# A change to a kernel

A Trainium2 kernel in raw Bass. Each change is traced through the code before it is run; then its result is given, and at the end why.

## The kernel

This version passes the check below. Parts that the changes do not touch are left out, as marked.

~~~python
from collections import namedtuple
from contextlib import ExitStack, contextmanager
import numpy as np
import concourse.bass as bass
import concourse.mybir as mybir
F32 = mybir.dt.float32
F32R = mybir.dt.float32r
BF16 = mybir.dt.bfloat16
I32 = mybir.dt.int32
U8 = mybir.dt.uint8
ALU = mybir.AluOpType
ACT = mybir.ActivationFunctionType
# ... lines 13 to 129 left out
def attention(nc, st, name, heads, hd, cross, w, bias=None, plus_one=False, mask=None, mask_dram=None,
# ... lines 131 to 172 left out
        for i, (kind, part) in enumerate(parts):
# ... lines 174 to 177 left out
    with ExitStack() as ctx:
# ... lines 179 to 213 left out
        sems = ["xcur_ready", "ctx_ready", "kern_ready", "side_ready", "side_copied0", "side_copied1", "q_rotated", "k_rotated", "rope_step",
                "q_spread", "scores_ready", "masked_ready", "max_ready", "exp_done", "probs_turned", "probsT_ready", "values_done",
                "rsum_ready", "rinv_ready", "o_ready", "mask_loaded", "mask_ready", "bd_loaded", "first_tap", "tap_done", "sm_ready",
                "pool_tap", "rows_dve", "summed", "x_summed", "bias_added"]
        with turns_of(nc, B // per_turn) as turn, stage_sems(nc, sems + NORM_SEMS, looped=B > per_turn) as s, nc.Block(no_gpsimd_drain=True) as block:
# ... lines 219 to 246 left out
            def _(sp):
                for j in range(per_turn):
# ... lines 249 to 253 left out
                    if bd is not None:
                        if j >= 2:
                            sp.wait_ge(s.masked_ready, (j - 1) * groups)
# ... lines 257 to 325 left out
            def _(pe):
# ... lines 327 to 365 left out
                def scores(n):
# ... lines 367 to 378 left out
                    if again >= 0:
                        if masked:
                            pe.wait_ge(s.masked_ready, again + 1)
# ... lines 382 to 497 left out
            def _(dve):
# ... lines 499 to 542 left out
                def maxima(n):
# ... lines 544 to 549 left out
                    if masked:
# ... lines 551 to 563 left out
                        dve.tensor_tensor(s_sb[:, n % 2], rows, m, ALU.add).then_inc(s.masked_ready, 1)
                        dve.wait_ge(s.masked_ready, n + 1)
# ... lines 566 to 608 left out
def quad_attention(nc, st, name, w, bias=None, plus_one=False, rope=None, mask_dram=None):
# ... lines 610 to 617 left out
    with ExitStack() as ctx:
# ... lines 619 to 642 left out
        sems = ["vals_set", "probs_set", "shift_set", "x_biased",
# ... lines 644 to 647 left out
                "k_stored0", "k_stored1", "q_stored0", "q_stored1", "k_loaded0", "k_loaded1", "k_loaded2", "q_loaded0", "q_loaded1", "q_loaded2", "mask_loaded0", "mask_loaded1", "mask_ready", "masked_ready"]
        with stage_sems(nc, sems + NORM_SEMS) as s, nc.Block(no_gpsimd_drain=True) as block:
# ... lines 650 to 832 left out
            def _(pe):
# ... lines 834 to 874 left out
                def scores(h):
# ... lines 876 to 889 left out
                    if h >= 2:
                        pe.wait_ge(s.exp_done if mask_dram is None else s.masked_ready, h - 1)
# ... lines 892 to 955 left out
            def _(act):
# ... lines 957 to 977 left out
                def exponentials(h):
                    n, a = divmod(h, 2)
                    act.wait_ge(s.max_ready if mask_dram is None else s.masked_ready, h + 1)
# ... lines 981 to 1014 left out
            def _(dve):
# ... lines 1016 to 1078 left out
                def maxima(h):
                    n, a = divmod(h, 2)
                    dve.wait_ge(s.scores_ready, h + 1)
                    if mask_dram is not None:
# ... lines 1083 to 1089 left out
                        for i in range(2):
# ... lines 1091 to 1093 left out
                            if i == 1:
                                last.then_inc(s.masked_ready, 1)
# ... lines 1096 to 1130 left out
                    if h < halves:
                        maxima(h)
                    if i == 0 and j > 0:
                        inverses(j - 1)
                    if i == 3 and j > 0:
                        outputs(j - 1)
                    if i == 6 and j > 0:
                        normalise_vector(dve, norm, s, j - 1)
                    for x in items[h][1]:
                        copy_out(x)
                    if 0 <= h - 1 < halves:
                        copy_turned(h - 1)
                    for x in items[h][2]:
                        copy_out(x)
def self_heads(nc, st, name, w, bias=None, mask=None, conv=None, xT=None, inner=None, between=None):
    H, HD = 16, 16
    G = PER_QUAD
    T_BANK, O_BANK, SIDE = 4, 6, 7
    HALF = B // 2
    AHEAD, STAGED = 2, 4
    xT = st.XT if xT is None else xT
    with ExitStack() as ctx:
        def sb(n, shape, dt=F32):
            return ctx.enter_context(nc.sbuf_tensor(f"{name}_{n}", shape, dt))
        norm = all_batches(nc, ctx, st, f"{name}_heads")
        q_pad = sb("q_pad", [P, 2, KT, B, S])
        kT = sb("kT", [P, KT, B, S])
        vals = sb("vals", [S, 2, KT * G, 2 * 2, HD])
        s_sb = sb("s_sb", [S, 3, G, S])
        probs = sb("probs", [S, 3, G, S])
        probsT = sb("probsT", [S, 2, G, G * S])
        nmax = sb("nmax", [S, 3, G])
        rsum, rinv = sb("rsum", [S, B, H]), sb("rinv", [S, B, H])
        rinv_wide = sb("rinv_wide", [S, 2, D])
        r_sb, o_norm = sb("r_sb", [P, 2, KT * S]), sb("o_norm", [P, 2, KT * S])
        if inner:
            norm.xnew = norm.resid
        staged = sb("staged", [S, STAGED, H // 2, REL]) if between else None
        bd = sb("bd", [S, 2, H, S]) if between else None
        kept = sb("kept", [S, 3, G, S + 2]) if conv else None
        taps = sb("taps", [S, 2, H * 3 * TAP_PITCH]) if conv else None
        sems = ["vals_set", "kept_set", "x_biased", "q_ready", "q_even_copied", "q_odd_copied", "k_ready", "k_copied", "v_ready", "v_copied",
                "scores_ready", "masked_ready", "exp_done", "turned", "even_copied", "odd_copied", "values_done",
                "inv_ready", "inv_widened", "inv_spread", "inv_copied", "o_ready", "y_added",
                "kept_ready", "conv_ready", "taps_loaded0", "taps_loaded1", "x_summed",
                "bd_ready", "bd_first_copied", "bd_second_copied", "bd_stored0", "bd_stored1", "bd_stored2", "bd_stored3", "bd_loaded0", "bd_loaded1"]
        with stage_sems(nc, sems + NORM_SEMS) as s, nc.Block(no_gpsimd_drain=True) as block:
            x_b = lambda j: st.X[:, j, :]
            head = lambda r, n: 8 * (n // 2) + 2 * r + n % 2
            score_bank = lambda r: st.ps[0:S, r, 0:G * S].rearrange("q (n k) -> q n k", n=G)
            turned_tile = lambda g: st.ps[0:S, T_BANK + g % 2, 0:G * S]
            o_tile = st.ps[:, O_BANK, 0:KT * S]
            side = st.ps[:, SIDE]
            side_order = []
            for j in range(B + 2):
                side_order += [("y", j - 2, 0)] if j >= 2 else []
                side_order += [("inv", j - 1, 0)] if 1 <= j <= B else []
                side_order += [("v", j + 1, 0)] if j + 1 < B else []
                side_order += [("k", 1, j)] if j < KT else []
                side_order += [("turn_x", j - 2, 0)] if j >= 2 else []
            order = slice(None, None, -1) if conv else slice(None)
            def front_bank(kind, half, part):
                if kind == "k" and half > 0 or kind == "v" and half > 0:
                    return SIDE
                return {"k": 4, "q": 6, "v": 0}[kind] + part if half == 0 else 4 + part
            before = dict(zip(side_order[1:], side_order[:-1]))
            def wait_side(pe, x):
                if x not in before:
                    pe.wait_ge(s.q_even_copied, KT)
                    pe.wait_ge(s.q_odd_copied, KT)
                    return
                kind, j, part = before[x]
                if kind == "k":
                    pe.wait_ge(s.k_copied, KT * j + part + 1)
                elif kind == "v":
                    pe.wait_ge(s.v_copied, j + 1)
                elif kind == "inv":
                    pe.wait_ge(s.inv_copied, j + 1)
                elif kind == "y":
                    pe.wait_ge(s.y_added, j + 1)
# ... lines 1211 to 1217 stand in the diff
                unit = part // 2
                if unit >= STAGED:
                    eng.wait_ge(bd_stored[unit % STAGED], 16 * (unit // STAGED))
            def load(sp, j):
                for unit in (2 * j, 2 * j + 1):
                    sp.wait_ge(bd_stored[unit % STAGED], 16 * (unit // STAGED + 1))
                if j >= 2:
                    sp.wait_ge(s.masked_ready, G * (j - 1))
                sp.dma_start(bd[:, j % 2], between.skewed(j)).then_inc(bd_loaded[j % 2], 16)
            if between:
                @block.sync
                def _(sp):
                    def store(j):
                        for unit in (2 * j, 2 * j + 1):
                            sp.wait_ge(s.bd_first_copied, 2 * unit + 2)
                            sp.wait_ge(s.bd_second_copied, 2 * unit + 2)
                            sp.dma_start(between.rows(j)[:, (unit % 2) * (H // 2):(unit % 2 + 1) * (H // 2), :], staged[:, unit % STAGED]).then_inc(bd_stored[unit % STAGED], 16)
                    for j in range(AHEAD):
                        store(j)
                    for j in range(AHEAD):
                        load(sp, j)
                    for j in range(AHEAD, B):
                        store(j)
                        load(sp, j)
            if conv:
                @block.sync
                def _(sp):
                    for j in range(B):
                        if j >= 2:
                            sp.wait_ge(s.conv_ready, G * (j - 1))
                        sp.dma_start(taps[:, j % 2, :], conv.windows(j)).then_inc((s.taps_loaded0, s.taps_loaded1)[j % 2], 16)
            @block.gpsimd
            def _(pool):
                if conv:
                    pool.memset(kept[:], 0.0).then_inc(s.kept_set, 1)
                pool.memset(vals[:], 0.0).then_inc(s.vals_set, 1)
                if bias is not None:
                    for j in range(B):
                        pool.tensor_tensor(norm.resid[:, j, :], x_b(j), bias, ALU.add).then_inc(s.x_biased, 1)
                for j in range(B):
                    pool.wait_ge(s.inv_ready, j + 1)
                    if j >= 2:
                        pool.wait_ge(s.inv_spread, j - 1)
                    pool.tensor_copy(rinv_wide[:, j % 2, :].rearrange("q (h d) -> q h d", d=HD),
                                     rinv[:, j, :].unsqueeze(2).to_broadcast([S, H, HD])).then_inc(s.inv_widened, 1)
                    rstd_pool(pool, norm, s, j)
                    if inner:
                        pool.tensor_tensor(x_b(j), norm.resid[:, j, :], x_b(j), ALU.add).then_inc(s.x_summed, 1)
                        if j == B - 1:
                            pool.wait_ge(s.x_summed, j + 1)
            @block.tensor
            def _(pe):
                def project(kind, j, part):
                    bank = front_bank(kind, j, part)
                    if kind in ("q", "k"):
                        for k in range(KT):
                            last = pe.matmul(st.ps[:, bank, 0:HALF * S], (w.q if kind == "q" else w.k)[:, k, part * P:(part + 1) * P],
                                             xT[:, k, j * HALF:(j + 1) * HALF, :], start=(k == 0), stop=(k == KT - 1))
                        last.then_inc(s.q_ready if kind == "q" else s.k_ready, 1)
                    else:
                        for k in range(KT):
                            last = pe.matmul(st.ps[0:S, bank, 0:D], xT[:, k, j, :], w.v[:, k, :], start=(k == 0), stop=(k == KT - 1))
                        last.then_inc(s.v_ready, 1)
                def on_the_side(kind, j, part=0):
                    wait_side(pe, (kind, j, part))
                    if kind in ("k", "v"):
                        project(kind, j, part)
                    elif kind == "inv":
                        pe.wait_ge(s.inv_widened, j + 1)
                        for m in range(KT):
                            last = pe.matmul(side[:, m * S:(m + 1) * S], rinv_wide[:, j % 2, m * P:(m + 1) * P], st.ident[0:S, 0:S], start=True, stop=True)
                        last.then_inc(s.inv_spread, 1)
                    elif kind == "y":
                        pe.wait_ge(s.o_ready, j + 1)
                        for m in range(KT):
                            last = pe.matmul(side[0:S, 0:D], o_norm[:, j % 2, m * S:(m + 1) * S], w.o[:, m, :], start=(m == 0), stop=(m == KT - 1))
                        last.then_inc(s.y_ready, 1)
                    else:
                        pe.wait_ge(s.xnew_ready, j + 1)
                        for k in range(KT):
                            last = pe.transpose(side[:, k * S:(k + 1) * S], norm.xnew[:, j, k * P:(k + 1) * P], st.ident[0:S, 0:S])
                        last.then_inc(s.xnew_turned, 1)
                def positions(part):
                    j, q = divmod(part, 4)
                    m = q // 2
                    if part % (4 * HALF) == 0:
# ... lines 1304 to 1312 stand in the diff
                    for par in range(2):
                        for i in range(2):
                            r = 2 * (q % 2) + i
                            group = slice(SLOT * r, SLOT * (r + 1))
                            last = pe.matmul(st.ps[0:S, bd_bank(part) + i, par * REL:(par + 1) * REL], q_pad[group, par, m, j, :], between.pT[group, m, :],
                                             start=True, stop=True, tile_position=(SLOT * r, 0))
                    last.then_inc(s.bd_ready, 1)
                def scores(j):
                    if between:
                        pe.wait_ge(s.bd_first_copied, min(4 * (j + AHEAD), 4 * B))
                        pe.wait_ge(s.bd_second_copied, min(4 * (j + AHEAD), 4 * B))
                    if j == 0:
                        pe.wait_ge(s.v_copied, 1)
                    if j % HALF == 0:
                        pe.wait_ge(s.k_copied, KT * (j // HALF + 1))
                        pe.wait_ge(s.q_even_copied, KT * (j // HALF + 1))
                        pe.wait_ge(s.q_odd_copied, KT * (j // HALF + 1))
                    if j > 0:
                        pe.wait_ge(s.masked_ready, G * j)
                    for n in range(G):
                        m, par = divmod(n, 2)
                        for r in range(G):
                            group = slice(SLOT * r, SLOT * (r + 1))
                            last = pe.matmul(score_bank(r)[:, n, :], q_pad[group, par, m, j, :], kT[group, m, j, :], start=True, stop=True,
                                             tile_position=(SLOT * r, 0))
                    last.then_inc(s.scores_ready, 1)
                def convolve(g):
                    j, r = divmod(g, G)
                    if r == 0:
                        pe.wait_ge((s.taps_loaded0, s.taps_loaded1)[j % 2], 16 * (j // 2 + 1))
                    pe.wait_ge(s.kept_ready, g + 1)
                    for n in range(G):
                        for c in range(3):
                            first = ((G * r + n) * 3 + c) * TAP_PITCH
                            last = pe.matmul(score_bank(r)[:, n, :], taps[:, j % 2, first:first + S], kept[:, g % 3, n, c:c + S],
                                             start=(c == 0), stop=(c == 2))
                    last.then_inc(s.conv_ready, 1)
                def turn(g):
                    pe.wait_ge(s.exp_done, g + 1)
                    if g < 2:
                        pe.wait_ge(s.q_even_copied, 2 * KT)
                        pe.wait_ge(s.q_odd_copied, 2 * KT)
                    else:
                        pe.wait_ge((s.even_copied, s.odd_copied)[g % 2], g // 2)
                    for n in range(G):
                        last = pe.transpose(turned_tile(g)[:, n * S:(n + 1) * S], probs[:, g % 3, n, :], st.ident[0:S, 0:S])
                    last.then_inc(s.turned, 1)
                def values(j):
                    pe.wait_ge(s.even_copied, 2 * j + 2)
                    pe.wait_ge(s.odd_copied, 2 * j + 2)
                    pe.wait_ge(s.v_copied, j + 1)
                    if j > 0:
                        pe.wait_ge(s.o_ready, j)
                    for n in range(G):
                        m, par = divmod(n, 2)
                        for r in range(G):
                            last = pe.matmul(st.ps[SLOT * r:SLOT * (r + 1), O_BANK, m * S:(m + 1) * S],
                                             vals[:, j % 2, m * G + r, 2 * par:2 * par + 2, :], probsT[:, j % 2, r, n * S:(n + 1) * S],
                                             start=(par == 0), stop=(par == 1), tile_position=(0, SLOT * r))
                    last.then_inc(s.values_done, 1)
                for part in range(KT):
                    project("k", 0, part)
                for part in range(KT):
                    project("q", 0, part)
                if between:
                    pe.wait_ge(s.k_copied, KT)
                    for part in range(4 * AHEAD):
                        positions(part)
                    pe.wait_ge(s.bd_first_copied, 4 * AHEAD)
                    pe.wait_ge(s.bd_second_copied, 4 * AHEAD)
                project("v", 0, 0)
                for j in range(B + 2):
                    if j == 0 or conv and j < B:
                        scores(j)
                    if j == 0:
                        for part in range(KT):
                            project("q", 1, part)
                    if 1 <= j <= B:
                        turn(G * j - 2)
                    if j >= 2:
                        on_the_side("y", j - 2)
                    if conv and j < B:
                        convolve(G * j)
                    if 1 <= j <= B:
                        turn(G * j - 1)
                    if conv and j < B:
                        convolve(G * j + 1)
# ... lines 1400 to 1423 stand in the diff
                        if conv:
                            convolve(G * j + 3)
                        turn(G * j + 1)
                    if j >= 2:
                        on_the_side("turn_x", j - 2)
            @block.scalar
            def _(act):
                def copy_q(j):
                    act.wait_ge(s.q_ready, KT * j + 2)
                    ps = st.ps[:, front_bank("q", j, 1), 0:HALF * S].rearrange("p (b t) -> p b t", t=S)
                    for par in range(2):
                        act.activation(q_pad[:, par, 1, j * HALF:(j + 1) * HALF, order], ps, ACT.Copy, scale=st.minus_quarter16[:, par:par + 1]).then_inc(s.q_odd_copied, 1)
                def copy_out(kind, j, part=0):
                    if kind == "k":
                        act.wait_ge(s.k_ready, KT * j + part + 1)
                        act.activation(kT[:, part, j * HALF:(j + 1) * HALF, :].rearrange("p b t -> p (b t)"),
                                       st.ps[:, front_bank("k", j, part), 0:HALF * S], ACT.Copy).then_inc(s.k_copied, 1)
                    elif kind == "inv":
                        act.wait_ge(s.inv_spread, j + 1)
                        act.activation(r_sb[:, j % 2, :], side[:, 0:KT * S], ACT.Copy).then_inc(s.inv_copied, 1)
                    else:
                        act.wait_ge(s.xnew_turned, j + 1)
                        act.activation(inner.turned[:, :, j, :] if inner else st.XT[:, :, j, :], side[:, 0:KT * S].rearrange("p (k t) -> p k t", k=KT), ACT.Copy).then_inc(s.x_stored, 1)
                def copy_positions(part):
                    act.wait_ge(s.bd_ready, part + 1)
                    wait_staged(act, part)
                    act.activation(staged_tile(part, 1), bd_tile(part, 1), ACT.Copy).then_inc(s.bd_second_copied, 1)
                def exponentials(g):
                    j, r = divmod(g, G)
                    act.wait_ge(s.masked_ready, g + 1)
                    if g >= 3:
                        act.wait_ge(s.turned, g - 2)
                    for n in range(G):
                        hd = head(r, n)
                        last = act.activation(probs[:, g % 3, n, :], s_sb[:, g % 3, n, :], ACT.Exp, scale=-1.0, bias=nmax[:, g % 3, n:n + 1],
                                              accum_out=rsum[:, j, hd:hd + 1])
                    last.then_inc(s.exp_done, 1)
                def copy_turned(g):
                    j, r = divmod(g, G)
                    act.wait_ge(s.turned, g + 1)
                    if j >= 2:
                        act.wait_ge(s.values_done, j - 1)
                    act.activation(probsT[:, j % 2, r, :], turned_tile(g), ACT.Copy).then_inc(s.odd_copied, 1)
                for part in range(KT):
                    copy_out("k", 0, part)
                copy_q(0)
                if between:
                    for part in range(4 * AHEAD):
                        copy_positions(part)
                for j in range(B + 2):
                    if conv and 1 <= j <= B:
                        exponentials(G * j - 1)
                    if not conv and j < B:
                        exponentials(G * j)
                    if 1 <= j <= B:
                        copy_turned(G * j - 1)
                    if j < B:
                        if conv:
                            exponentials(G * j)
                        else:
                            exponentials(G * j + 1)
# ... lines 1485 to 1505 stand in the diff
                        copy_out("turn_x", j - 2)
            @block.vector
            def _(dve):
                def copy_q(j):
                    dve.wait_ge(s.q_ready, KT * j + 1)
                    ps = st.ps[:, front_bank("q", j, 0), 0:HALF * S].rearrange("p (b t) -> p b t", t=S)
                    for par in range(2):
                        dve.tensor_scalar(q_pad[:, par, 0, j * HALF:(j + 1) * HALF, order], ps, st.minus_quarter16[:, par:par + 1], None, ALU.mult).then_inc(s.q_even_copied, 1)
                def copy_positions(part):
                    dve.wait_ge(s.bd_ready, part + 1)
                    wait_staged(dve, part)
                    dve.tensor_copy(staged_tile(part, 0), bd_tile(part, 0)).then_inc(s.bd_first_copied, 1)
                def copy_values(j):
                    dve.wait_ge(s.v_ready, j + 1)
                    if j == 0:
                        dve.wait_ge(s.vals_set, 1)
                    if j >= 2:
                        dve.wait_ge(s.values_done, j - 1)
                    heads = lambda t: t.rearrange("k (g c d) -> k g c d", c=2, d=HD)
                    dve.tensor_copy(vals[:, j % 2, :, 0:4:3, :], heads(st.ps[0:S, front_bank("v", j, 0), 0:D])).then_inc(s.v_copied, 1)
                def keep(g):
                    j, r = divmod(g, G)
                    dve.wait_ge(s.scores_ready, j + 1)
                    if g == 0:
                        dve.wait_ge(s.kept_set, 1)
                    if g >= 3:
                        dve.wait_ge(s.conv_ready, g - 2)
                    dve.tensor_tensor(kept[:, g % 3, :, 1:S + 1], score_bank(r), conv.keep.unsqueeze(1).to_broadcast([S, G, S]), ALU.mult).then_inc(s.kept_ready, 1)
                def maxima(g):
                    j, r = divmod(g, G)
                    if conv:
                        dve.wait_ge(s.conv_ready, g + 1)
                    else:
                        dve.wait_ge(s.scores_ready, j + 1)
                    if g >= 3:
                        dve.wait_ge(s.exp_done, g - 2)
                    if between and r == 0:
                        dve.wait_ge(bd_loaded[j % 2], 16 * (j // 2 + 1))
                    for n in range(G):
                        if between:
                            add = bd[:, j % 2, head(r, n), :]
                        else:
                            add = conv.mask if conv else mask
                        last = dve.tensor_tensor_reduce(s_sb[:, g % 3, n, :], score_bank(r)[:, n, :], add, 1.0, -3 * MASKED,
                                                        ALU.add, ALU.min, nmax[:, g % 3, n:n + 1])
                    last.then_inc(s.masked_ready, 1)
                def copy_turned(g):
                    j, r = divmod(g, G)
                    dve.wait_ge(s.turned, g + 1)
                    if j >= 2:
                        dve.wait_ge(s.values_done, j - 1)
                    dve.tensor_copy(probsT[:, j % 2, r, :], turned_tile(g)).then_inc(s.even_copied, 1)
                def inverses(j):
                    dve.wait_ge(s.exp_done, G * (j + 1))
                    dve.reciprocal(rinv[:, j, :], rsum[:, j, :]).then_inc(s.inv_ready, 1)
                def outputs(j):
                    dve.wait_ge(s.values_done, j + 1)
                    dve.wait_ge(s.inv_copied, j + 1)
                    dve.tensor_tensor(o_norm[:, j % 2, :], o_tile, r_sb[:, j % 2, :], ALU.mult).then_inc(s.o_ready, 1)
                def add_output(j):
                    dve.wait_ge(s.y_ready, j + 1)
                    if bias is not None:
                        dve.wait_ge(s.x_biased, j + 1)
                    dve.tensor_tensor(norm.resid[:, j, :], side[0:S, 0:D], x_b(j) if bias is None else norm.resid[:, j, :], ALU.add).then_inc(s.y_added, 1)
                    dve.wait_ge(s.y_added, j + 1)
                    norm_stats_vector(dve, norm, s, j)
                copy_q(0)
                if between:
                    for part in range(4 * AHEAD):
                        copy_positions(part)
                copy_values(0)
                for j in range(B + 2):
                    if j < B:
                        if conv:
                            keep(G * j)
                            keep(G * j + 1)
                        else:
                            maxima(G * j)
                    if j == 0:
                        copy_q(1)
                    if 1 <= j <= B:
                        inverses(j - 1)
                        copy_turned(G * j - 2)
                    if j < B:
                        maxima(G * j + (0 if conv else 1))
                        if conv:
                            keep(G * j + 2)
# ... lines 1593 to 1604 stand in the diff
                    if j >= 2:
                        if inner:
                            dve.wait_ge(s.x_summed, j - 1)
                        normalise_vector(dve, norm, s, j - 2, *((inner.gain, inner.shift) if inner else ()))
                    if j < B:
                        maxima(G * j + (2 if conv else 3))
                    if conv and 1 <= j <= B:
                        outputs(j - 1)
# ... lines 1613 to 1623 stand in the diff
                        outputs(j - 1)
def wide_heads(nc, st, name, w, bias):
    H, HD, PAIRS, T = 16, 64, 8, 3
    rows = [min(KROWS, KEYS - t * KROWS) for t in range(T)]
    T_BANK, O_BANK, SIDE, SIDES = 2, 4, 5, 3
    K_RING = 4
    PER_HALF = PAIRS // 2
    VW = PER_HALF * P
    pairs = B * PAIRS
    halves = 2 * B
    items = {p: [[], [], []] for p in range(-3, pairs + 2 * PAIRS)}
    for half in range(1, halves):
        for t in range(T):
            items[PER_HALF * half - 2 + t][1].append(("v", half, t))
    for jj in range(1, B // 2):
        for g in range(PER_HALF):
            items[PAIRS * (2 * jj - 1) + 2 * g + 2][2].append(("q", jj, g))
    for j in range(B):
        items[PAIRS * (j + 1) + 5][2].append(("y", j, 0))
        items[PAIRS * (j + 1) + 7][2].append(("turn_x", j, 0))
    last_slot = max(p for p in items if any(items[p]))
    front = [("q", 0, g) for g in range(PER_HALF)] + [("v", 0, t) for t in range(T)]
    side_order = front + [x for p in range(last_slot + 1) for part in items[p] for x in part]
    place = {x: c for c, x in enumerate(side_order)}
    side_bank = lambda x: SIDE + place[x] % SIDES
    with ExitStack() as ctx:
        def sb(n, shape, dt=F32):
            return ctx.enter_context(nc.sbuf_tensor(f"{name}_{n}", shape, dt))
        norm = all_batches(nc, ctx, st, f"{name}_heads")
        qT = sb("qT", [P, PAIRS, 2, S])
        kT = sb("kT", [P, K_RING, KEYS])
        vals = sb("vals", [KROWS, 2, T, VW])
        probs = sb("probs", [S, 3, 2, T * KROWS])
        probsT = sb("probsT", [KROWS, 2, 2, T * S])
        nmax = sb("nmax", [S, 2, 2])
        rsum, rinv = sb("rsum", [S, 2, 2]), sb("rinv", [S, 2, 2])
        o_norm = sb("o_norm", [P, 2, PAIRS * S])
        bias_rows = sb("bias_rows", [S, D])
        v_high, v_low = sb("v_high", [P, KT, PAIRS * P]), sb("v_low", [P, KT, PAIRS * P])
        x_high, x_low = sb("x_high", [P, 2, KT, KEYS + 1]), sb("x_low", [P, 2, KT, KEYS + 1])
        r = lambda ap: ap.bitcast(F32R)
        sems = ["probs_set", "bias_made", "bias_ready", "x_biased", "q_ready", "q_copied", "v_ready", "v_copied",
                "scores_ready", "max_ready", "exp_done", "turned", "even_copied", "odd_copied", "values_done", "o_copied",
                "inv_ready", "scaled", "y_added", "spare_set", "v_high_set", "v_low_set", "x_high_set", "x_low_set",
                "k_loaded0", "k_loaded1", "k_loaded2", "k_loaded3"]
        with stage_sems(nc, sems + NORM_SEMS) as s, nc.Block(no_gpsimd_drain=True) as block:
            x_b = lambda j: st.X[:, j, :]
            pair_tile = st.ps[0:S, 0:2, 0:KEYS]
            turned_tile = lambda i: st.ps[0:KROWS, T_BANK + i, 0:T * S]
            o_tile = st.ps[:, O_BANK, 0:PER_HALF * S]
            k_loaded = [s.k_loaded0, s.k_loaded1, s.k_loaded2, s.k_loaded3]
            @block.sync
            def _(sp):
                for p in range(pairs):
                    if p >= K_RING:
                        sp.wait_ge(s.scores_ready, p - K_RING + 1)
                    sp.dma_start(kT[:, p % K_RING, :], st.keys64[p]).then_inc(k_loaded[p % K_RING], 16)
            def wait_side(pe, x):
                if place[x] < SIDES:
                    return
                kind, n, part = side_order[place[x] - SIDES]
                if kind == "q":
                    pe.wait_ge(s.q_copied, PER_HALF * n + part + 1)
                elif kind == "v":
                    pe.wait_ge(s.v_copied, T * n + part + 1)
                elif kind == "y":
                    pe.wait_ge(s.y_added, n + 1)
                else:
                    pe.wait_ge(s.x_stored, n + 1)
            @block.gpsimd
            def _(pool):
                pool.tensor_copy(r(x_high[:, :, :, KEYS]), st.head_mask[64].unsqueeze(1).to_broadcast([P, 2, KT])).then_inc(s.spare_set, 1)
                pool.tensor_copy(r(x_low[:, :, :, KEYS]), st.head_mask[64].unsqueeze(1).to_broadcast([P, 2, KT])).then_inc(s.spare_set, 1)
                pool.memset(probs[:], 0.0).then_inc(s.probs_set, 1)
                pool.wait_ge(s.bias_ready, 1)
                for j in range(B):
                    pool.tensor_tensor(norm.resid[:, j, :], x_b(j), bias_rows[:], ALU.add).then_inc(s.x_biased, 1)
                for j in range(B):
                    rstd_pool(pool, norm, s, j)
            @block.tensor
# ... lines 1704 to 2022 left out
def l1_attn(nc, st, dram):
# ... lines 2024 to 2033 left out
    with ExitStack() as ctx:
# ... lines 2035 to 2191 left out
        with ExitStack() as ctx2:
# ... lines 2193 to 2198 left out
            KEY_TILES, KEYS_AHEAD, STAGED, KEY_LAG = 8 * B, 6, 3, 5
# ... lines 2200 to 2687 left out
        self.before, self.ones = sb("before", [S, S]), sb("ones", [S, S])
# ... lines 2689 to 3891 left out
~~~

## The check

Each version is built for the chip and then run in the instruction-level simulator with its race detector on. The run must end, and the outputs must be finite and agree with the reference within bounds. A version can fail by a data race, a semaphore race, a deadlock, NaN or inf, wrong values, a read of memory that it has not written, or a refusal by the build. The simulator fills memory that was never written with NaN and refuses most reads of bytes that still belong to an earlier tile.

## Change 1, to the kernel above

~~~diff
--- before.py
+++ after.py
@@ -1211,7 +1211,7 @@
                 else:
                     pe.wait_ge(s.x_stored, j + 1)
             bd_stored, bd_loaded = (s.bd_stored0, s.bd_stored1, s.bd_stored2, s.bd_stored3), (s.bd_loaded0, s.bd_loaded1)
-            bd_bank = lambda part: 2 * (part % 4) if part < 4 * AHEAD else 0
+            bd_bank = lambda part: 2 * (part % 4) if part < 4 * AHEAD else 2 * (part % 2)
             bd_tile = lambda part, i: st.ps[0:S, bd_bank(part) + i, 0:2 * REL]
             staged_tile = lambda part, i: staged[:, part // 2 % STAGED, 4 * (part % 2) + 2 * i:4 * (part % 2) + 2 * i + 2, :].rearrange("q h r -> q (h r)")
             def wait_staged(eng, part):
@@ -1304,9 +1304,10 @@
                         pe.wait_ge(s.q_even_copied, KT * (j // HALF + 1))
                         pe.wait_ge(s.q_odd_copied, KT * (j // HALF + 1))
                     if part >= 4 * AHEAD:
-                        pe.wait_ge(s.masked_ready, G * (j - AHEAD) + 2)
-                        pe.wait_ge(s.bd_first_copied, part)
-                        pe.wait_ge(s.bd_second_copied, part)
+                        pe.wait_ge(s.masked_ready, G * (j - AHEAD) + (4 if part % 2 else 2))
+                        if q >= 2:
+                            pe.wait_ge(s.bd_first_copied, part - 1)
+                            pe.wait_ge(s.bd_second_copied, part - 1)
                     elif part >= 4:
                         pe.wait_ge(s.bd_first_copied, part - 3)
                         pe.wait_ge(s.bd_second_copied, part - 3)
@@ -1400,24 +1401,19 @@
                     if 1 <= j <= B:
                         values(j - 1)
                     more = between and j + AHEAD < B
-                    if more:
-                        positions(4 * (j + AHEAD))
                     if 1 <= j <= B:
                         on_the_side("inv", j - 1)
-                    if more:
-                        positions(4 * (j + AHEAD) + 1)
                     if j < B:
                         if conv:
                             convolve(G * j + 2)
                         turn(G * j)
-                    if more:
-                        positions(4 * (j + AHEAD) + 2)
                     if j + 1 < B:
                         on_the_side("v", j + 1)
                     if j < KT:
                         on_the_side("k", 1, j)
                     if more:
-                        positions(4 * (j + AHEAD) + 3)
+                        for part in range(4 * (j + AHEAD), 4 * (j + AHEAD + 1)):
+                            positions(part)
                     if not conv and j + 1 < B:
                         scores(j + 1)
                     if j < B:
@@ -1485,21 +1481,17 @@
                     if 1 <= j <= B:
                         copy_out("inv", j - 1)
                     more = between and j + AHEAD < B
-                    if more:
-                        copy_positions(4 * (j + AHEAD))
                     if j == 0:
                         copy_q(1)
                     if j < B:
                         exponentials(G * j + (1 if conv else 2))
-                    if more:
-                        copy_positions(4 * (j + AHEAD) + 1)
-                        copy_positions(4 * (j + AHEAD) + 2)
                     if j < KT:
                         copy_out("k", 1, j)
+                    if more:
+                        for part in range(4 * (j + AHEAD), 4 * (j + AHEAD + 1)):
+                            copy_positions(part)
                     if j < B:
                         exponentials(G * j + (2 if conv else 3))
-                    if more:
-                        copy_positions(4 * (j + AHEAD) + 3)
                     if j < B:
                         copy_turned(G * j + 1)
                     if j >= 2:
@@ -1593,12 +1585,8 @@
                     if j >= 2:
                         add_output(j - 2)
                     more = between and j + AHEAD < B
-                    if more:
-                        copy_positions(4 * (j + AHEAD))
                     if j < B:
                         maxima(G * j + (1 if conv else 2))
-                    if more:
-                        copy_positions(4 * (j + AHEAD) + 1)
                     if j < B:
                         if conv:
                             keep(G * j + 3)
@@ -1613,11 +1601,10 @@
                     if j < B:
                         copy_turned(G * j)
                     if more:
-                        copy_positions(4 * (j + AHEAD) + 2)
+                        for part in range(4 * (j + AHEAD), 4 * (j + AHEAD + 1)):
+                            copy_positions(part)
                     if j + 1 < B:
                         copy_values(j + 1)
-                    if more:
-                        copy_positions(4 * (j + AHEAD) + 3)
                     if conv and j < B:
                         maxima(G * j + 3)
                     if not conv and 1 <= j <= B:
~~~

### Trace

1. The diff, in order.
   - `bd_bank`: later parts move from banks 0-1 only to `2 * (part % 2)`, so banks 0-1 or 2-3.
   - `positions`, `part >= 4 * AHEAD`: the `masked_ready` threshold becomes +4 for odd parts and stays +2 for even ones. The waits on `bd_first_copied` and `bd_second_copied` become `part - 1`, and only for `q >= 2`.
   - PE loop: four separate `positions` calls become one run after side items "v" and "k", before `scores(j + 1)`.
   - ACT loop: four `copy_positions` calls move between `copy_out("k", 1, j)` and `exponentials(G * j + 3)`.
   - DVE loop, first part: two `copy_positions` calls are removed around `maxima(G * j + 2)`.
   - DVE loop, second part: all four calls now stand after `copy_turned(G * j)` and before `copy_values(j + 1)`.

2. Banks. With AHEAD = 2, parts 8, 9, 10, 11 use banks 0-1, 2-3, 0-1, 2-3. `score_bank(r)` is bank r, and O_BANK is 6, T_BANK 4-5, SIDE 7. The new tiles therefore overlap only the score banks. The tile width `2 * REL` is unchanged.

3. Could part 8 overwrite scores still being read? At loop j = 0, part 8 has j' = 2, so it waits for `masked_ready >= 4*(2-2)+2 = 2`. `maxima(0)` and `maxima(1)`, which read banks 0 and 1, are then done. Part 9 waits for 4, so `maxima(2)` and `maxima(3)` are done with banks 2 and 3. At j = 1, parts 12 and 13 wait for 6 and 8. The thresholds cover the readers.

4. Could part 10 overwrite part 8 before its copy? It has q = 2 and waits for both copy counters at 9. Each counter rises once per part, in order on its own engine, so 9 means parts 0 to 8 are copied. Part 11 waits for 10, covering part 9. For q < 2, the previous bd tile in those banks was copied before `scores(j)`, which waits for `4 * (j + AHEAD)` on both counters. No overwrite.

5. Does `scores(j + 1)` still follow the copies? At j = 0 it waits for `min(4*3, 4*B)` on both counters and `masked_ready >= 4`. Parts 8 to 11 are issued just before it, so 12 is the matching count. Data protection holds.

6. Staging. `wait_staged` for parts 8 and 9 has unit 4, slot 0, and needs `bd_stored0 >= 16`; the sync engine issues that store in its first two `store` calls. Units 4 and 5 need only stores 0 and 1. The store waits count copies, which are still made in part order. This side is unaffected.

7. Does ACT run into a circle with its grouped copies? Before them it runs `exponentials(0)`, `(1)`, `copy_q(1)`, `exponentials(2)` and `copy_out("k", 1, 0)`. Part 9 needs `masked_ready >= 4`, so `maxima(3)`, which waits for `exp_done >= 1`. That comes from `exponentials(0)`. `exponentials(3)` is not needed, and its own `turned >= 1` comes from `turn(0)`, issued before the positions. The exponentials form no circle.

8. The side bank. What must PE pass before reaching `positions(8)` at j = 0? The order is `scores(0)`, `project("q", 1, part)`, `turn(0)`, `on_the_side("v", 1)`, `on_the_side("k", 1, 0)`, then the four positions. `side_order` at j = 0 gets ("v", 1, 0), then ("k", 1, 0), since `j + 1 < B` and `j < KT`. Neither "y", "inv" nor "turn_x" is added.

9. `wait_side` for ("v", 1, 0): it is first, absent from `before`, and waits for `q_even_copied` and `q_odd_copied` at KT, already met by `copy_q(0)` on each engine. The projection into bank 7 raises `v_ready` to 2.

10. `wait_side` for ("k", 1, 0): `before` gives ("v", 1, 0), so the line is `pe.wait_ge(s.v_copied, j + 1)` with j = 1, that is `v_copied >= 2`. Who increments it? Only `copy_values` on DVE: `copy_values(0)` before the loop gives 1, and `copy_values(1)` gives 2.

11. Where does DVE stand? At j = 0 it runs `maxima(0)`, `copy_q(1)`, `maxima(1)`, `maxima(2)`, `maxima(3)`, `copy_turned(0)`, then `copy_positions(8)`. That begins with `dve.wait_ge(s.bd_ready, part + 1)`, which is 9. `bd_ready` is raised once per `positions` call; the prologue made parts 0 to 7, so it stands at 8. `copy_values(1)` is behind this wait in the same program.

12. Can anything else break the circle? PE waits for `v_copied >= 2` before `positions(8)`; DVE waits for `bd_ready >= 9` before `copy_values(1)`. ACT is in `copy_out("k", 1, 0)`, waiting for `k_ready >= KT + 1`, which PE would raise only after the blocked wait. ACT increments neither `v_copied` nor `bd_ready`. The sync engine waits for copy counts at unit 4, also blocked. The Trainium skill gives each engine its own instruction stream, with semaphores as the only link (Trainium Architecture), so no engine skips its wait.

13. Did the earlier order have the same circle? There PE issued parts 8, 9 and 10 before side items "v" and "k"; DVE copied 8, 9 and 10, then ran `copy_values(1)`, and only then waited for part 11. PE's `v_copied >= 2` could be met. The new order puts all four parts after "k" on PE but all four copies before `copy_values` on DVE, which crosses them.

14. Reach: `more` needs `between` and `2 < B`. The call site with `between` and the value of B are left out; the edited code only has effect under these conditions.

15. Weighing: the bank and count changes hold up, so no race or wrong value is expected ahead of the stall. The circle at j = 0 is independent of timing and is met on every schedule. The forecast is a deadlock between PE on `v_copied` and DVE on `bd_ready`.

Verdict before the run: it deadlocks (chance of passing: 3 in 100).

### Result

The version deadlocked.

~~~text
DeadlockException: Deadlock detected!
simulate(): machine quiescent with 49 timeline(s) still parked — deadlock:
  core 0 I-12106: parked on SemWait { wait: SyncWait { sync_type: semaphore, id: 154, ant_name: Some("bd_first_copied"), wait_mode: sem_ge_imm, wait_value: Some(10), wait_reg: None }, receive_overhead_ns: 0 }
  core 0 I-12169: parked on SemWait { wait: SyncWait { sync_type: semaphore, id: 142, ant_name: Some("inv_ready"), wait_mode: sem_ge_imm, wait_value: Some(1), wait_reg: None }, receive_overhead_ns: 35 }
  core 0 I-12326: parked on SemWait { wait: SyncWait { sync_type: semaphore, id: 134, ant_name: Some("v_copied"), wait_mode: sem_ge_imm, wait_value: Some(2), wait_reg: None }, receive_overhead_ns: 29 }
[cut]
~~~

## Trying a fix

Steps 10 to 12 found this circle. The `v_copied` 2 wait is PE's in `wait_side`; `bd_first_copied` 10 fits the store of unit 4, and `inv_ready` 1 the pool. The rest is cut. The cure is `copy_values(j + 1)` ahead of DVE's grouped copies, matching PE's order.

~~~diff
--- before.py
+++ after.py
@@ -1601,9 +1601,9 @@
                     if j < B:
                         copy_turned(G * j)
+                    if j + 1 < B:
+                        copy_values(j + 1)
                     if more:
                         for part in range(4 * (j + AHEAD), 4 * (j + AHEAD + 1)):
                             copy_positions(part)
-                    if j + 1 < B:
-                        copy_values(j + 1)
                     if conv and j < B:
                         maxima(G * j + 3)
~~~

`copy_values(j + 1)` needs only `v_ready` at j + 2 and, from j = 1, `values_done` at j; PE raises both before "k" and the positions. No wait count changes. ACT already takes "k" before its copies, and `scores(j + 1)` follows all four parts. The remaining risk is a later circle or race that the stall hid, perhaps in left-out norm code; the printed orders show none. Chance of passing: 92 in 100.

The patched version passed the check.

The run confirms that moving `copy_values(j + 1)` ahead of the grouped copies removes the stall and that no later circle or race showed in the simulator; the patched version was not run on a chip. The patch cures the fault: every wait and count stays, and only two pieces of DVE's program order change places. The regrouped positions, the new banks and the thresholds are all kept.

## Why change 1 failed

The deciding rule comes from the code: no `wait_ge` may depend on an increment that stands behind a wait for its own later work. The overview page of the Trainium skill gives each engine its own instruction stream, synchronised only by semaphores. A chip would therefore hang too (not run).

Before the change, PE issued only the last of the four `positions` calls after the side items "v" and "k", and DVE ran `copy_values(j + 1)` just before copying that part.

The trace in hindsight. Steps 10 and 11 decided the case, and both hold. The DVE wait on `bd_ready` is not in the uncut part of the message, but the code fixes it.

Step 14 left B and the caller with `between` open. The parked `bd_first_copied` wait fits `store(2)`, so the `between` path ran and B is greater than AHEAD. The patched version keeps the banks and thresholds examined in steps 2 to 5, and the check accepts them.

To carry over. When work is regrouped on several engines at once, write out each engine's new order for the first iteration, and for each later one whose calls or waits differ, and check the handoffs for a circle. Include indirect waits such as the side bank's wait for the previous item's copy.
